# A change to a kernel

A Trainium2 kernel in raw Bass. Each change is traced through the code before it is run; then its result is given, and at the end why.

## The inputs

The reference program's inputs, by name, type and shape:

~~~text
x: float32 [2, 2048, 512]
cond_1024: float32 [2, 512]
L0_cond_Wm: float32 [512, 3072]
L0_cond_bm: float32 [3072]
L0_cond_Lam_re: float32 [128]
L0_cond_Lam_im: float32 [128]
L0_cond_B_re: float32 [128, 512]
L0_cond_B_im: float32 [128, 512]
L0_cond_C_re: float32 [512, 128]
L0_cond_C_im: float32 [512, 128]
L0_cond_D_diag: float32 [512]
L0_cond_log_step: float32 [128]
L0_cond_Wc: float32 [512, 1024]
L0_cond_bc: float32 [1024]
L0_cond_W1: float32 [512, 2048]
L0_cond_b1: float32 [2048]
L0_cond_W2: float32 [2048, 512]
L0_cond_b2: float32 [512]
L1_cond_ln_g: float32 [512]
L1_cond_ln_b: float32 [512]
L1_cond_Wg: float32 [512, 512]
L1_cond_bg: float32 [512]
L1_cond_Wb: float32 [512, 512]
L1_cond_bb: float32 [512]
L1_cond_Wqkv: float32 [1536, 512]
L1_cond_bqkv: float32 [1536]
L1_cond_Wp: float32 [512, 512]
L1_cond_bp: float32 [512]
L1_cond_W1: float32 [2048, 512]
L1_cond_b1: float32 [2048]
L1_cond_W2: float32 [512, 2048]
L1_cond_b2: float32 [512]
~~~

## The kernel

This version passes the check below. Parts that the changes do not touch are left out, as marked.

~~~python
import concourse.bass as bass
from concourse import mybir
from contextlib import ExitStack
B, L, D = 2, 2048, 512
OPERAND_STEP = 128
P = 128
KT = D // P
FF = 2048
FT = FF // P
HEADS, HD = 16, 32
HG = P // HD
NG = HEADS // HG
CH = 512
NCH = L // CH
# ... lines 15 to 60 left out
def prep_stage(nc, sb, sem, psum, a, ident, columns, s5, x, wgb, lent, vec_dram):
# ... lines 62 to 77 left out
    ld_ssm, ld_cond, ld_row, ld_wc, ld_wgb = (sem(f"prep_ld_{n}") for n in ("ssm", "cond", "row", "wc", "wgb"))
# ... lines 79 to 94 left out
    with nc.Block() as block:
        @block.sync
        def _(sp):
            sp.dma_start(cond[:, :], a["cond_1024"]).then_inc(ld_cond, 16)
            for n, name in enumerate(("Lam_re", "Lam_im", "log_step")):
                sp.dma_start(lam[:, n:n + 1], a["L0_cond_" + name].rearrange("(p o) -> p o", o=1)).then_inc(ld_ssm, 16)
            for n, name in enumerate(("B_re", "B_im")):
                sp.dma_start(b_in[:, n, :], a["L0_cond_" + name]).then_inc(ld_ssm, 16)
            for n, name in enumerate(("C_re", "C_im")):
# ... lines 104 to 107 left out
            for b in range(B):
                for at, n, name in ((0, 6, "L0_cond_bm"), (6, 2, "L0_cond_bc"), (8, 1, "L1_cond_bg"), (9, 1, "L1_cond_bb")):
                    sp.dma_start(mod[b:b + 1, at:at + n, :], rows(a[name], n)).then_inc(ld_row, 16)
                for at, name in enumerate(("L1_cond_ln_g", "L1_cond_ln_b")):
                    sp.dma_start(ln_gb[b:b + 1, at:at + 1, :], rows(a[name], 1)).then_inc(ld_row, 16)
            sp.dma_start(wc[:, :, :], a["L0_cond_Wc"].rearrange("(k p) n -> p k n", p=P)).then_inc(ld_wc, 16)
            for n, name in enumerate(("Wg", "Wb")):
# ... lines 115 to 132 left out
        def _(pe):
# ... lines 134 to 145 left out
            for group, first in enumerate(range(0, 10, SIDE)):
                if group == 0:
                    pe.wait_ge(ld_wm[0], 32)
                    pe.wait_ge(ld_wm[1], 32)
                if group == 1:
# ... lines 151 to 157 left out
                if group == 2:
# ... lines 159 to 182 left out
        def _(act):
# ... lines 184 to 189 left out
            for n, times in enumerate((2.0, -2.0)):
# ... lines 191 to 315 left out
def s5_stage(nc, sb, sem, psum, a, ident, columns, s5, x, ahead, w1_stage, y_first, vec_dram, y_dram):
# ... lines 317 to 345 left out
    def sync(sp):
# ... lines 347 to 361 left out
        for piece, tile in enumerate(w1_stage[:2]):
# ... lines 363 to 468 left out
    def vector(dve):
# ... lines 470 to 527 left out
        for c in range(STEPS):
# ... lines 529 to 539 left out
            for n, (v, table) in enumerate(((re, cos), (im, sin), (im, cos), (re, sin))):
                dve.tensor_tensor(prod[:, n, :], v, table[:, :], ALU.mult).then_inc(prod_ready, 1)
            dve.wait_ge(prod_ready, 4 * (c + 1))
            for n, out in enumerate((re, im)):
# ... lines 544 to 548 left out
            for n, (v, table) in enumerate(((re, cos), (im, sin), (im, cos), (re, sin))):
# ... lines 550 to 555 left out
    def gpsimd(pool):
        def turn(c):
            for n, op in enumerate((ALU.add, ALU.subtract)):
# ... lines 559 to 562 left out
        def turn_back(c):
            for n, op in enumerate((ALU.subtract, ALU.add)):
# ... lines 565 to 595 left out
def ffn_stage(nc, sb, sem, psum, a, ident, columns, state_space, ahead, w1_middle, later, stage, y_first, vec_dram, y_dram, z_dram):
# ... lines 597 to 639 left out
    def held(w, p):
        return next((n, pieces.index((w, p))) for n, pieces in enumerate(HELD) if (w, p) in pieces)
# ... lines 642 to 650 left out
        tile, before = held(w, p)
        if before:
            engine.wait_ge(w_ld[tile], 16 * before)
    def wait_split(engine, w, p):
        if (w, p) in LO_DVE:
            engine.wait_ge(wlo_dve, LO_DVE.index((w, p)) * FP + 1)
        else:
            engine.wait_ge(wlo_pool, FP * (POOL.index((w, p)) + 1))
# ... lines 659 to 930 left out
    def gpsimd(pool):
# ... lines 932 to 942 left out
        for n, (w, p) in enumerate(POOL):
# ... lines 944 to 978 left out
def load_max_rows(sp, queries, neg_rows, signal):
    row = queries[3 * HD:3 * HD + 1, :, :].bitcast(F32).rearrange("o h (t r i) -> o (h t) r i", r=4, i=32)
    for r in range(4):
        sp.dma_start(row[:, :, r, :], neg_rows[32 * r:32 * r + HG * TT, :].bitcast(F32)).then_inc(signal, 16)
def qkv_stage(nc, sb, sem, psum, a, ident, columns, feed, ahead, w1_middle, later, wq, rows_0, first, z_dram, sum_dram, q_dram, k_dram, v_dram):
    NC = B * NCH
# ... lines 985 to 1037 left out
    def sync(sp):
        sp.dma_start(bp_all[:, :], a["L1_cond_bp"].rearrange("(o d) -> o d", o=1).broadcast_to((P, D))).then_inc(bp_ld, 16)
        def load_rows(tile, dram, row, part, at, signal):
            src = dram.rearrange("e (g h d) t -> e g d h t", h=HG, d=HD)[part, 0, :, :, at:at + tile.shape[2]]
            sp.dma_start(tile[row * HD:(row + 1) * HD, :, :].bitcast(F32), src).then_inc(signal, 16)
        def step(c, n, nxt, search):
            begins, ends = (isinstance(c, int) and c == at for at in (NCH, NC - 1))
# ... lines 1045 to 1048 left out
            if ends:
                sp.wait_ge(v_ready, TT * (NC - 1))
                for row, part in enumerate((0, 0, 1)):
                    load_rows(first["queries1"], q_dram, row, part, CH, second_ld)
            for m in range(NM):
# ... lines 1054 to 1061 left out
                for part, tile in enumerate((o_hi[m % NO], o_lo[m % NO])):
# ... lines 1063 to 1067 left out
            for t in range(TT):
                if ends and t == 1:
# ... lines 1070 to 1157 left out
    def vector(dve):
# ... lines 1159 to 1180 left out
        def step(c, n, nxt, search):
            todo = [] if search is None else list(range(sum(map(sum, LOOKS[:search])), sum(map(sum, LOOKS[:search + 1]))))
            def find(number):
                for _ in range(number):
                    j = todo.pop(0)
                    kc, qt, h = product(j)
                    at = h * TT + qt
                    dve.wait_ge(max_ready, j + 1)
                    dve.tensor_reduce(first["part_max"][:, at, kc:kc + 1], psum[:, MX[j % 3], :], AX.X, ALU.max).then_inc(max_read, 1)
            for m in range(NM):
                if nxt is not None and m == 2:
                    moments(c + 1, nxt)
                if nxt is not None and m == 3:
                    gather_moments(c + 1)
                if nxt is not None and m == 5:
                    inverse(c + 1)
                if nxt is not None and m == 6:
                    normalise(c + 1, nxt)
                find(0 if search is None else LOOKS[search][m])
                dve.wait_ge(ohi_ready, NM * c + m + 1)
                dve.scalar_tensor_tensor(out=o_lo[m % NO][:, :], in0=psum[:, QK + m % 3, :], scalar=b_col[:, m:m + 1],
                                         in1=o_hi[m % NO][:, :].bitcast(F32), op0=ALU.add, op1=ALU.subtract).then_inc(olo_ready, 1)
            if nxt is None:
                dve.wait_ge(clear, 1)
                dve.wait_ge(max_read, HG * TT * NCH)
                negate_maxima(dve, first, turning, 0, row_ready)
            if nxt is not None:
                split(c + 1, nxt, (0, 1))
            for t in range(TT):
                take_values(c, t)
                if t == 0 and nxt is not None:
                    split(c + 1, nxt, (2, 3))
        dve.sem_inc(norm_ready, 1)
        dve.sem_inc(stat, MOMENT_STEPS)
        dve.sem_inc(ln_chain, INVERSE_STEPS)
        dve.sem_inc(uhi_ready, KT)
        dve.sem_inc(z_ld[0], 16)
        for stored in v_st:
            dve.sem_inc(stored, 16)
        dve.memset(first["maxima"][:, :], 0.0).then_inc(clear, 1)
        dve.wait_ge(consts, 10)
        dve.wait_ge(bv_ready, 1)
        steps(dve, step)
    def gpsimd(pool):
        def set_ones():
            feed["rows_read"](pool)
            pool.wait_ge(biased, 1)
            pool.wait_ge(ulo_ready, KT * (NCH + 1) + U_FREE)
            pool.memset(first["keys"][3 * HD:P, :, :].bitcast(F32), 1.0).then_inc(row_ones, 1)
            for tile in (first["queries"], first["queries1"]):
                pool.memset(tile[3 * HD:P, :, :].bitcast(F32), 0.0).then_inc(row_ones, 1)
            pool.wait_ge(row_ones, 3)
        def add_bias(c, n, rows):
            pool.wait_ge(norm_ready, c + 1)
            for t in range(TT):
                added = pool.tensor_tensor(z[n][:, t, :], rows[:, t, :], bp_all[:, :], ALU.add)
            added.then_inc(biased, 1)
        def split(c, n):
            for k in range(KT):
                pool.wait_ge(uhi_ready, KT * c + k + 1)
                pool.tensor_tensor(u_lo[n][:, k, :], u[k % 2][:, :], u_hi[n][:, k, :].bitcast(F32), ALU.subtract).then_inc(ulo_ready, 1)
        def step(c, n, nxt, search):
            if isinstance(c, int) and c == NCH:
                set_ones()
            if nxt is not None:
                add_bias(c + 1, nxt, z[nxt])
                split(c + 1, nxt)
        pool.wait_ge(bp_ld, 16)
        pool.wait_ge(wt_tp, 3 * KT)
        add_bias(0, 0, rows_0)
        steps(pool, step)
    return {"sync": sync, "tensor": tensor, "scalar": scalar, "vector": vector, "gpsimd": gpsimd}
def attention_stage(nc, sb, sem, psum, a, ident, spare, wp, later, first, q_dram, k_dram, v_dram, att_dram):
    R = 3 * HD
    NKT = L // P
    NKC = L // CH
    BLOCKS = NG * B * NCH
    PAIRS = NKT // 2
    NPROB, NPAIR, NQ = 6, 5, 3
    MAXES = HG * TT * NKC
    UNITS = HG * NKT
    AV_LAG, SUM_LAG = 3, 8
    GROUPS = [tuple(PAIRS * count + p for p in group) for count in range(BLOCKS)
              for group in (((0, 1, 2, 3), (4, 5, 6, 7)) if count < BLOCKS - 1 else ((0, 1), (2, 3), (4, 5), (6, 7)))]
    DIRECT = len(GROUPS) - 2
    OF = {number: g for g, group in enumerate(GROUPS) for number in group}
    FOLDS = {number: n for n, number in enumerate(number for group in GROUPS[:DIRECT] for number in group[1:])}
    RATE, AHEAD, TURN_KT = 4, 20, 12
    FIRST_TURN = 14
    sb("att_pad", [P, OPERAND_STEP - HD])
    keys = [first["keys"]] + [sb(f"keys{b}", [P, HG, L], F32R) for b in range(1, B)]
    queries = [first["queries"], first["queries1"]] + [sb(f"queries{n}", [P, HG, CH], F32R) for n in range(2, NQ)]
    values = [sb(f"values{b}", [P, NKT, P]) for b in range(B)]
    probs = [sb(f"probs{n}", [P, HG, CH]) for n in range(NPROB)]
    pair = [sb(f"pair{n}", [P, HG, CH]) for n in range(NPAIR - 1)] + [spare]
    ones = sb("att_ones", [P, HD])
    part_max, maxima = first["part_max"], first["maxima"]
    rows = sb("att_rows", [HG * TT, P], F32R)
    (o_sum, att), den = first["outs"], sb("den", [P, CH])
    v_st, v_stores = first["v_st"], 16 * ((TT // 2) * B * NCH + 1)
    summed = sb("summed", [P, CH])
    inv = sb("den_inverse", [P, CH // HD])
    att_hi, att_lo = sb("att_hi", [P, CH], F32R), sb("att_lo", [P, CH], F32R)
    k_ld = [[sem(f"k_ld{b}{half}") for half in range(2)] for b in range(B)]
    v_ld = [sem(f"v_ld{b}") for b in range(B)]
    q_ld, row_ld = [sem(f"q_ld{n}") for n in range(NQ)], sem("row_ld")
    att_st, consts = sem("att_st"), sem("att_consts")
    ones_ld, wp_ld, rows_zero = sem("ones_ld"), sem("wp_ld"), sem("queries_rows_zero")
    sc_ready, exp_ready = sem("scores_ready"), sem("exp_ready")
    av_ready, pair_ready, folded, sums_ready = sem("av_ready"), sem("pair_ready"), [sem(f"pairs_folded{n}") for n in range(2)], sem("sums_ready")
    max_ready, max_read, max_final, neg_ready = (sem(n) for n in ("max_ready", "max_read", "max_final", "neg_ready"))
    o_copied, den_turned, att_ready = (sem(n) for n in ("o_copied", "den_turned", "att_ready"))
    inverted, spread = sem("den_inverted"), sem("inverse_spread")
    weighed, att_split, half_made = sem("att_weighed"), sem("att_split"), sem("half_made")
    SC, MX, OUT = 0, 3, 7
    NMX = 4
    def place(count):
        w = count % (B * NCH)
        return w // 2 % B, w // (2 * B) * 2 + w % 2
    def group(count):
        return count // (B * NCH)
    def query_loads(count):
        return 64 * (count // NQ + (1 if count % NQ else 0))
    def searched(tile):
        return min((RATE + 1) * tile, RATE * tile + AHEAD, MAXES * (BLOCKS - 1))
    def fold_wait(engine, n):
        engine.wait_ge(folded[n % 2], 16 * (n // 2 + 1))
    SUMMED_AT = {2 * group[-1] + 1 + SUM_LAG: g for g, group in enumerate(GROUPS[:DIRECT])}
    WP_AT = (BLOCKS - 1) * NKT + 3
    WP_SLOTS = [(MAXES + 1) * (BLOCKS - 1) + k + sum(1 for tile in SUMMED_AT if tile <= WP_AT + k) for k in range(KT)]
    wt_tp, whi_ready, wlo_ready = (sem(f"p_{n}") for n in ("wt_tp", "whi", "wlo"))
    def turn_of(tile):
        if tile == FIRST_TURN:
            return 1
        if tile % NKT == TURN_KT and 1 < tile // NKT + 1 < BLOCKS:
            return tile // NKT + 1
        return None
    def sync(sp):
        def load_keys(g, b, half, n):
            src = k_dram.rearrange("e (g h d) t -> e g d h t", h=HG, d=HD)
            at, n_tok = half * (L // 2), L // 2
            sp.dma_start(keys[b][n * HD:(n + 1) * HD, :, at:at + n_tok].bitcast(F32),
                         src[n % 2, g, :, :, b * L + at:b * L + at + n_tok]).then_inc(k_ld[b][half], 16)
        def load_values(g, b):
            sp.dma_start(values[b][:, :, :],
                         v_dram[b * L:(b + 1) * L, g * P:(g + 1) * P].rearrange("(n p) c -> p n c", p=P)).then_inc(v_ld[b], 16)
        def load_queries(count, row):
            src = q_dram.rearrange("e (g h d) t -> e g d h t", h=HG, d=HD)
            b, chunk = place(count)
            at = b * L + chunk * CH
            sp.dma_start(queries[count % NQ][row * HD:(row + 1) * HD, :, :].bitcast(F32),
                         src[row // 2, group(count), :, :, at:at + CH]).then_inc(q_ld[count % NQ], 16)
        def clear_row(count):
            zero, row = (queries[count % NQ][n:n + 1, :, :].bitcast(F32) for n in (R + 1, R))
            sp.dma_start(row, zero).then_inc(q_ld[count % NQ], 16)
        def load_max_row(count):
            sp.wait_ge(neg_ready, count)
            row = queries[count % NQ][R:R + 1, :, :].bitcast(F32).rearrange("o h (t i) -> o (h t) i", i=P)
            sp.dma_start(row, rows[:, :].bitcast(F32)).then_inc(row_ld, 16)
        def store(count):
            b, chunk = place(count)
            g = group(count)
            sp.wait_ge(att_ready, count + 2)
            for part, tile in enumerate((att_hi, att_lo)):
                sp.dma_start(att_dram[part, g * P:(g + 1) * P, b * L + chunk * CH:b * L + (chunk + 1) * CH],
                             tile[:, :].bitcast(F32)).then_inc(att_st, 16)
        sp.sem_inc(att_st, 32)
        for half in range(2):
            sp.sem_inc(k_ld[0][half], 48)
        sp.sem_inc(q_ld[1], 64)
        for stored in v_st:
            sp.wait_ge(stored, 16 * ((TT // 2) * NCH + 1))
        load_values(0, 0)
        for b in range(1, B):
            sp.dma_start(keys[b][R:P, :, :].bitcast(F32), keys[0][R:P, :, :].bitcast(F32)).then_inc(ones_ld, 16)
        sp.wait_ge(rows_zero, 1)
        for row in range(3):
            load_queries(2, row)
        clear_row(2)
        for half in range(2):
            for n in range(3):
                load_keys(0, 1, half, n)
        for stored in v_st:
            sp.wait_ge(stored, v_stores)
        load_values(0, 1)
        def ends(count):
            return count >= 0 and place(count)[1] == NCH - 1 and group(count) < NG - 1
        def scored(count, tiles):
            sp.wait_ge(sc_ready, UNITS * count + HG * tiles)
        for count in range(BLOCKS):
            b, g = place(count)[0], group(count)
            renewed = count + NQ - 1
            for row in range(3):
                scored(count, 1 + 3 * row)
                if count > 0 and renewed < BLOCKS:
# ... lines 1376 to 1400 stand in the diff
                    sp.dma_start(wp[:, :, :], a["L1_cond_Wp"].rearrange("(m p) k -> p m k", p=P)).then_inc(wp_ld, 16)
                else:
                    sp.wait_ge(wt_tp, KT)
                sp.wait_ge(att_st, 32 * (BLOCKS - B * NCH + B * ahead + 2))
                later["load_result"](sp, 0, ahead)
                if ahead == 0:
                    sp.wait_ge(av_ready, NKT * count)
                    later["load_rows"](sp, 0, 0)
        scored(BLOCKS - 1, NKT)
        store(BLOCKS - 2)
        later["load_rows"](sp, 0, 1)
        later["load_vectors"](sp)
        store(BLOCKS - 1)
    def tensor(pe):
        items = [0]
        def ring_slot():
            number = items[0]
            items[0] += 1
            if number >= NMX:
                pe.wait_ge(max_read, number - NMX + 1)
            return psum[:, MX + number % NMX, :]
        def search(s):
            count, j = s // MAXES + 1, s % MAXES
            kc, qt, h = j // (HG * TT), j // HG % TT, j % HG
            b, _ = place(count)
            if j == 0:
                pe.wait_ge(q_ld[count % NQ], query_loads(count))
            if j in (0, MAXES // 2):
                pe.wait_ge(k_ld[b][2 * j // MAXES], 48 * (group(count) + 1))
            nc.tensor.matmul(ring_slot(), queries[count % NQ][:, h, qt * P:(qt + 1) * P],
                             keys[b][:, h, kc * CH:(kc + 1) * CH], start=True, stop=True).then_inc(max_ready, 1)
        def turn(count):
            pe.wait_ge(max_final, count)
            nc.tensor.transpose(ring_slot()[0:HG * TT, 0:P], maxima[:, 0:HG * TT], ident[:, :]).then_inc(max_ready, 1)
        def score(count, kt, h):
            if kt == 0 and h == 0 and count > 0:
                pe.wait_ge(row_ld, 16 * count)
            unit = UNITS * count + HG * kt + h
            if unit >= 3:
                pe.wait_ge(exp_ready, unit - 2)
            nc.tensor.matmul(psum[:, SC + unit % 3, :], keys[place(count)[0]][:, h, kt * P:(kt + 1) * P],
                             queries[count % NQ][:, h, :], start=True, stop=True).then_inc(sc_ready, 1)
        def weigh(tile):
            count, kt = tile // NKT, tile % NKT
            b, _ = place(count)
            pe.wait_ge(exp_ready, HG * (tile + 1))
            if kt == 0:
                pe.wait_ge(o_copied, count + 1)
                pe.wait_ge(v_ld[b], 16 * (group(count) + 1))
            for h in range(HG):
                mm = nc.tensor.matmul(psum[h * HD:(h + 1) * HD, OUT, :], values[b][:, kt, h * HD:(h + 1) * HD],
                                      probs[tile % NPROB][:, h, :], start=(kt == 0), stop=(kt == NKT - 1))
            mm.then_inc(av_ready, 1)
        def turn_weight(k):
            pe.wait_ge(wp_ld, 16)
            slot = ring_slot()
            for m in range(KT):
                mm = pe.transpose(slot[:, m * P:(m + 1) * P], wp[:, m, k * P:(k + 1) * P], ident[:, :])
            mm.then_inc(wt_tp, 1)
        def total(g):
            first_pair, last_pair = GROUPS[g][0], GROUPS[g][-1]
            if g < DIRECT:
                fold_wait(pe, FOLDS[last_pair])
                addends = [pair[last_pair % NPAIR]]
            elif g == DIRECT:
                pe.wait_ge(pair_ready, last_pair + 1)
                addends = [pair[first_pair % NPAIR], pair[last_pair % NPAIR]]
            else:
                pe.wait_ge(pair_ready, first_pair + 1)
                pe.wait_ge(exp_ready, UNITS * BLOCKS)
                addends = [pair[first_pair % NPAIR], probs[2 * last_pair % NPROB], probs[(2 * last_pair + 1) % NPROB]]
            slot = ring_slot()
            for n, addend in enumerate(addends):
                for h in range(HG):
                    mm = nc.tensor.matmul(slot[h * HD:(h + 1) * HD, :], ones[:, :], addend[:, h, :],
                                          start=(n == 0), stop=(n == len(addends) - 1))
            mm.then_inc(sums_ready, 1)
        for tile in range(BLOCKS * NKT):
            count, kt = tile // NKT, tile % NKT
            found = range(searched(tile), searched(tile + 1))
# ... lines 1481 to 1485 left out
            for h in range(HG):
                score(count, kt, h)
# ... lines 1488 to 1499 left out
        weigh(BLOCKS * NKT - 2)
        total(DIRECT)
        weigh(BLOCKS * NKT - 1)
        total(DIRECT + 1)
    def scalar(act):
# ... lines 1505 to 1516 left out
        for tile in range(BLOCKS * NKT):
            count, kt = tile // NKT, tile % NKT
            if tile >= NPROB:
                act.wait_ge(av_ready, tile - NPROB + 1)
                act.wait_ge(pair_ready, (tile - NPROB) // 2 + 1)
            for h in range(HG):
                unit = HG * tile + h
                act.wait_ge(sc_ready, unit + 1)
                act.activation(probs[tile % NPROB][:, h, :], psum[:, SC + unit % 3, :], ACT.Exp).then_inc(exp_ready, 1)
                if count > 0 and kt == 1 and h == 1:
                    copy_out(count - 1)
                if count > 1 and kt == 3 and h == 1:
                    split_high(count - 2)
            if WP_AT <= tile < WP_AT + KT:
                k = tile - WP_AT
                act.wait_ge(wt_tp, k + 1)
                act.activation(later["wt_hi"][:, k, :], psum[:, MX + WP_SLOTS[k] % NMX, :], ACT.Copy).then_inc(whi_ready, 1)
        split_high(BLOCKS - 2)
        copy_out(BLOCKS - 1)
        split_high(BLOCKS - 1)
    def vector(dve):
        dve.memset(queries[2][R:P, :, :].bitcast(F32), 0.0).then_inc(rows_zero, 1)
        dve.memset(ones[:, :], float(D) ** 0.5).then_inc(consts, 1)
        items, maxed, last_sum = [0], [0], [0]
        def ring_slot():
            items[0] += 1
            return psum[:, MX + (items[0] - 1) % NMX, :]
        def max_slot():
            maxed[0] += 1
            dve.wait_ge(max_ready, maxed[0])
            return ring_slot()
        def find(s):
            count, j = s // MAXES + 1, s % MAXES
            kc, qt, h = j // (HG * TT), j // HG % TT, j % HG
            if j == 0 and count > 1:
                dve.wait_ge(max_final, count - 1)
            dve.tensor_reduce(part_max[:, h * TT + qt, kc:kc + 1], max_slot(), AX.X, ALU.max).then_inc(max_read, 1)
            if j == MAXES - 1:
                dve.wait_ge(max_read, items[0])
                if count > 1:
                    dve.wait_ge(neg_ready, count - 1)
                dve.tensor_reduce(maxima[:, 0:HG * TT], part_max[:, :, :], AX.X, ALU.max).then_inc(max_final, 1)
        def negate(count):
            if count > 1:
                dve.wait_ge(row_ld, 16 * (count - 1))
            dve.tensor_scalar(rows[:, :], max_slot()[0:HG * TT, 0:P], -1.0, None, ALU.mult).then_inc(neg_ready, 1)
            dve.wait_ge(neg_ready, count)
            dve.sem_inc(max_read, 1)
        def gather(g):
            count = GROUPS[g][0] // PAIRS
            dve.wait_ge(sums_ready, g + 1)
            slot = ring_slot()
            if GROUPS[g][0] % PAIRS == 0:
                if count > 0:
                    dve.wait_ge(den_turned, count)
                dve.tensor_copy(summed[:, :], slot).then_inc(max_read, 1)
            else:
                dve.wait_ge(max_read, last_sum[0])
                dve.tensor_tensor(summed[:, :], slot, summed[:, :], ALU.add).then_inc(max_read, 1)
            last_sum[0] = items[0]
        def split_weight(k):
            slot = ring_slot()
            dve.wait_ge(whi_ready, k + 1)
            dve.tensor_tensor(later["wt_lo"][:, k, :], slot, later["wt_hi"][:, k, :].bitcast(F32), ALU.subtract).then_inc(wlo_ready, 1)
            dve.wait_ge(wlo_ready, k + 1)
            dve.sem_inc(max_read, 1)
        def turn_sums(count):
            dve.wait_ge(max_read, last_sum[0])
            dve.wait_ge(att_ready, count + 1)
            if count == 0:
                dve.wait_ge(v_st[1], v_stores)
            dve.transpose(att[:, :], summed[:, :]).then_inc(den_turned, 1)
        def invert(count):
            dve.wait_ge(den_turned, count + 1)
            dve.reciprocal(inv[:, :], att[:, :].rearrange("p (c j) -> p c j", j=HD)[:, :, 0]).then_inc(inverted, 1)
        def spread_inverse(count):
            dve.wait_ge(inverted, count + 1)
            dve.transpose(den[:, :].rearrange("p (c j) -> p c j", j=HD),
                          inv[:, :].unsqueeze(2).broadcast_to((P, CH // HD, HD))).then_inc(spread, 1)
        for tile in range(BLOCKS * NKT):
            count, kt = tile // NKT, tile % NKT
            found = range(searched(tile), searched(tile + 1))
            if turn_of(tile) is not None:
# ... lines 1600 to 1608 stand in the diff
                gather(SUMMED_AT[tile])
            for s in found[2:]:
                find(s)
            if WP_AT <= tile < WP_AT + KT:
                split_weight(tile - WP_AT)
        gather(DIRECT)
        gather(DIRECT + 1)
        turn_sums(BLOCKS - 1)
        invert(BLOCKS - 1)
        spread_inverse(BLOCKS - 1)
    def gpsimd(pool):
        pool.sem_inc(att_ready, 1)
        def normalise(count):
            pool.wait_ge(spread, count + 1)
            pool.wait_ge(o_copied, count + 2)
            pool.tensor_tensor(att[:, :], o_sum[:, :], den[:, :], ALU.mult).then_inc(weighed, 1)
        def split_result(count):
            pool.wait_ge(att_split, count + 1)
            pool.tensor_tensor(att_lo[:, :], att[:, :], att_hi[:, :].bitcast(F32), ALU.subtract).then_inc(att_ready, 1)
        def fold(number):
            n = FOLDS[number]
            pool.wait_ge(pair_ready, number + 1)
            if n > 0 and number - 1 in FOLDS:
                fold_wait(pool, n - 1)
            if n >= 2:
                fold_wait(pool, n - 2)
            pool.dma_start(pair[number % NPAIR][:, :, :], pair[(number - 1) % NPAIR][:, :, :],
                           accum_op=ALU.add).then_inc(folded[n % 2], 16)
        for number in range(PAIRS * BLOCKS - 1):
# ... lines 1638 to 1644 stand in the diff
            if old >= 0 and GROUPS[OF[old]][-1] == old:
                pool.wait_ge(sums_ready, OF[old] + 1)
            elif old >= 0:
                fold_wait(pool, FOLDS[old + 1])
            target, even, odd = pair[number % NPAIR], probs[2 * number % NPROB], probs[(2 * number + 1) % NPROB]
            nth = GROUPS[OF[number]].index(number)
            if nth == 3:
                pool.tensor_tensor(target[:, 0:HG // 2, :], even[:, 0:HG // 2, :], odd[:, 0:HG // 2, :], ALU.add).then_inc(half_made, 1)
                fold(number - 1)
                pool.wait_ge(half_made, OF[number] + 1)
                pool.tensor_tensor(target[:, HG // 2:HG, :], even[:, HG // 2:HG, :], odd[:, HG // 2:HG, :], ALU.add).then_inc(pair_ready, 1)
            else:
                pool.tensor_tensor(target[:, :, :], even[:, :, :], odd[:, :, :], ALU.add).then_inc(pair_ready, 1)
            if nth == 1 and number in FOLDS:
                fold(number)
            if nth == 0 and number > 0 and len(GROUPS[OF[number - 1]]) == 4:
                fold(number - 1)
        split_result(BLOCKS - 2)
        normalise(BLOCKS - 1)
        split_result(BLOCKS - 1)
    def scores_done(engine):
        engine.wait_ge(sc_ready, UNITS * BLOCKS)
    def banks_read(engine):
        engine.wait_ge(max_read, (MAXES + 1) * (BLOCKS - 1) + KT + len(GROUPS))
        engine.wait_ge(o_copied, BLOCKS + 1)
    def weights_ready(engine):
        engine.wait_ge(wlo_ready, KT)
    def stored(engine):
        engine.wait_ge(att_st, 32 * (BLOCKS + 1))
    return {"sync": sync, "tensor": tensor, "scalar": scalar, "vector": vector, "gpsimd": gpsimd, "scores_done": scores_done, "banks_read": banks_read, "weights_ready": weights_ready, "stored": stored}
def project_stage(nc, sb, sem, psum, a, attention, later, vec_dram, att_dram, sum_dram, out):
    wt_hi, wt_lo = (sb(f"wp_{n}", [P, KT, D], F32R) for n in ("hi", "lo"))
    att_hi, att_lo = [sb("p_att_hi0", [P, KT, CH], F32R)], [sb("p_att_lo0", [P, KT, CH], F32R)]
    att_hi.append(sb("p_att_hi1", [P, KT, CH], F32R))
    z_second = sb("p_z1", [P, TT, D])
    sb("p_between", [P, HG * TT * NCH + 3 * 32 + 2 * D + OPERAND_STEP - HD])
    gain = [sb(f"gain{b}", [P, D]) for b in range(B)]
    shift = [sb(f"shift{b}", [P, D]) for b in range(B)]
    slope = [sb(f"p_slope{b}", [P, TT, D]) for b in range(B)]
    h = [sb("p_h0", [P, TT, D])]
    att_lo.append(sb("p_att_lo1", [P, KT, CH], F32R))
    z = [sb("p_z0", [P, TT, D]), z_second]
    h.append(sb("p_h1", [P, TT, D]))
    result = [sb(f"p_result{b}", [P, TT, D]) for b in range(B)]
    stats = sb("p_stats", [P, TT, 6])
    moment = [sb(f"p_moment{b}", [P, TT, 2]) for b in range(B)]
    root, var, square = (sb(f"p_{n}", [P, TT]) for n in ("root", "var", "square"))
    rough, inv = ([sb(f"p_{n}{b}", [P, TT]) for b in range(B)] for n in ("rough", "inv"))
    gain_ld, shift_ld = sem("p_gain_ld"), sem("p_shift_ld")
    att_ld, z_ld, out_st = ([sem(f"p_{n}{b}") for b in range(B)] for n in ("att_ld", "z_ld", "out_st"))
    last_st = [sem(f"p_last_st{t}") for t in range(TT)]
    sum_ready, h_ready, stat, aggregated = (sem(f"p_{n}") for n in ("sum", "h", "stat", "aggregated"))
    var_ready, root_ready, inverse = sem("p_var_ready"), sem("p_root_ready"), sem("p_inverse")
    slope_ready, scaled_ready, moved_ready, result_ready = (sem(f"p_{n}") for n in ("slope", "scaled", "moved", "result"))
    late_ready = sem("p_late")
    H_FREE = B * TT
    INVERSE = 4
    LAST, HALF = B * NCH - 1, TT // 2
    def chunk(dram, i, b):
        return dram[b, i * CH:(i + 1) * CH].rearrange("(t p) d -> p t d", p=P)
    def load_result(sp, i, b):
        for part, tile in enumerate((att_hi[b], att_lo[b])):
            sp.dma_start(tile[:, :, :].bitcast(F32),
                         att_dram[part, :, b * L + i * CH:b * L + (i + 1) * CH].rearrange("(k p) t -> p k t", p=P)).then_inc(att_ld[b], 16)
    def load_rows(sp, i, b):
        sp.dma_start(z[b][:, :, :], chunk(sum_dram, i, b)).then_inc(z_ld[b], 16)
    def load_vectors(sp):
        for b in range(B):
            sp.dma_start(gain[b][:, :], vec_dram[V_GAIN_1, b:b + 1, :].broadcast_to((P, D))).then_inc(gain_ld, 16)
        for b in range(B):
            sp.dma_start(shift[b][:, :], vec_dram[V_SHIFT_1, b:b + 1, :].broadcast_to((P, D))).then_inc(shift_ld, 16)
    later.update(wt_hi=wt_hi, wt_lo=wt_lo, load_result=load_result, load_rows=load_rows, load_vectors=load_vectors)
    def steps(step):
        order = [(i, b) for i in range(NCH) for b in range(B)]
        for previous, at in zip([None] + order, order):
            step(*at, previous)
    def sync(sp):
        def store(i, b):
            sp.wait_ge(result_ready, TT * (B * i + b + 1))
            sp.dma_start(chunk(out, i, b), result[b][:, :, :]).then_inc(out_st[b], 16)
        attention["stored"](sp)
        def step(i, b, previous):
            if i < NCH - 1:
                sp.wait_ge(h_ready, TT * (B * i + b + 1) + H_FREE)
                load_result(sp, i + 1, b)
                load_rows(sp, i + 1, b)
            if previous:
                store(*previous)
        steps(step)
        for t in range(TT):
            if t < HALF:
                sp.wait_ge(result_ready, TT * LAST + t + 1)
            else:
# ... lines 1738 to 2026 left out
~~~

## The check

Each version is built for the chip and then run in the instruction-level simulator with its race detector on. The run must end, and the outputs must be finite and agree with the reference within bounds. A version can fail by a data race, a semaphore race, a deadlock, NaN or inf, wrong values, a read of memory that it has not written, or a refusal by the build. The simulator fills memory that was never written with NaN and refuses most reads of bytes that still belong to an earlier tile. The race detector takes semaphore waits and drains, with what follows from them, as order. Queue order serves between TensorE's matmuls and transposes, except in the row-tile case below; on another engine it does not order a compute instruction's write after an earlier compute instruction's read, whatever the distance. It also counts as data races, when nothing orders them, two engines on one PSUM bank and 32-partition quadrant, reads included; two matmuls from different row tiles of one tiling mode into one bank and quadrant; and two Pool instructions in which different Q7 cores both read or both write the same 16 partitions, the cores being counted from each operand's start partition. A wait on an engine's compute instruction covers its earlier compute instructions. Most reads of SBUF or PSUM bytes last written under another tensor's name are refused, padding included.

## Change 1, to the kernel above

~~~diff
--- before.py
+++ after.py
@@ -1376,25 +1376,33 @@
                     load_queries(renewed, row)
                     if row == 2:
                         clear_row(renewed)
-                if ends(count - 1):
-                    scored(count, 2 + 3 * row)
-                    load_keys(group(count - 1) + 1, place(count - 1)[0], 1, row)
-                if row == 0 and ends(count - 2):
-                    scored(count, 3)
+                if row == 0 and ends(count - 1):
+                    scored(count, 2)
+                    load_keys(group(count - 1) + 1, place(count - 1)[0], 0, 2)
+                if row == 1 and ends(count - 2):
+                    scored(count, 5)
                     sp.wait_ge(av_ready, NKT * (count - 1))
                     load_values(group(count - 2) + 1, place(count - 2)[0])
+            if ends(count - 1):
+                scored(count, 8)
+                load_keys(group(count - 1) + 1, place(count - 1)[0], 1, 0)
             if count > 1:
                 scored(count, 9)
                 store(count - 2)
             if ends(count):
-                for n in range(2):
-                    scored(count, 10 + n)
-                    load_keys(g + 1, b, 0, n)
+                scored(count, 10)
+                load_keys(g + 1, b, 0, 0)
+            if ends(count - 1):
+                scored(count, 11)
+                load_keys(group(count - 1) + 1, place(count - 1)[0], 1, 1)
             if count < BLOCKS - 1:
                 load_max_row(count + 1)
             if ends(count):
                 scored(count, 14)
-                load_keys(g + 1, b, 0, 2)
+                load_keys(g + 1, b, 0, 1)
+            if ends(count - 1):
+                scored(count, 14)
+                load_keys(group(count - 1) + 1, place(count - 1)[0], 1, 2)
             if count >= BLOCKS - B:
                 ahead = count - (BLOCKS - B)
                 if ahead == 0:
@@ -1600,9 +1608,9 @@
                 negate(turn_of(tile))
             for s in found[0:2]:
                 find(s)
-            if count > 0 and kt == 9:
+            if count > 0 and kt == 11:
                 turn_sums(count - 1)
-            if count > 0 and kt == 11:
+            if count > 0 and kt == 13:
                 invert(count - 1)
                 spread_inverse(count - 1)
             if tile in SUMMED_AT:
@@ -1638,7 +1646,7 @@
             count, p = number // PAIRS, number % PAIRS
             if p == 2 and count > 1:
                 split_result(count - 2)
-            if p == 6 and count > 0:
+            if p == 7 and count > 0:
                 normalise(count - 1)
             pool.wait_ge(exp_ready, 2 * HG * (number + 1))
             old = number - NPAIR
~~~

### Trace

1. The diff, in order.
 - Sync, row loop: the six key loads of a finished batch are rescheduled (`keys[b]`, `k_ld[b][half]`), and `load_values` moves from row 0 to row 1 (`values`, `v_ld`).
 - Sync, after the row loop: half 1, row 0 is loaded after `scored(count, 8)`.
 - Sync, `ends(count)`: half 0, row 0 after tile 10 and row 1 after 14. Under `ends(count - 1)`, half 1, row 1 after 11 and row 2 after 14. `load_max_row` sits between them.
 - Vector: `turn_sums(count - 1)` moves from kt 9 to 11 (`summed`, `att`, `den_turned`); `invert` and `spread_inverse` move from 11 to 13 (`inv`, `den`, `inverted`, `spread`).
 - Pool: `normalise(count - 1)` moves from p 6 to p 7 (`att`, `o_sum`, `den`, `weighed`).

2. Constants: HG = 4, NKT = 16, NCH = 4, B = 2, NG = 4, so BLOCKS = 32, PAIRS = 8, UNITS = 64. MAXES = 4·4·4 = 64, taking TT = CH/P = 4. `place` gives, for w = 0..7: (0,0),(0,1),(1,0),(1,1),(0,2),(0,3),(1,2),(1,3). `ends` holds for w = 5 (b 0) and w = 7 (b 1) in groups 0 to 2.

3. Are the key loads complete? For count 5: half 0 gets row 0 at (5,10), row 1 at (5,14) and row 2 at (6,2). Half 1 gets row 0 at (6,8), row 1 at (6,11) and row 2 at (6,14). That is three loads per half, 48 on each semaphore, as `48 * (group(count) + 1)` asks.

4. Does a load overwrite keys still being read? Half 0 is tokens 0 to 1023, score tiles 0 to 7. The load after `scored(5, 10)` waits for sc_ready 64·5 + 40, past tile 7. Half 1 is loaded in block 6, when all of block 5's scores are done. Searches that read `keys[0]` in this group end with s = 319, issued by tile 75, in block 4; a wait on a later matmul covers them. No reader is left behind. For count 7 the same holds one batch later, with loads in blocks 7 and 8.

5. Do the new keys come in time, without a cycle? `searched(tile)` is 4·tile + 20 here. The search for count 8 starts at s = 448, tile 107, block 6 kt 11, and needs half 0, whose last load follows `scored(6, 2)`. It also needs queries 8, whose last row follows `scored(6, 7)`. Half 1 is needed at s = 480, tile 115, block 7 kt 3; its last load follows `scored(6, 14)`. Each issue precedes its need in PE order. For b 1, s = 576 falls at tile 139 (block 8 kt 11) and s = 608 at tile 147 (block 9 kt 3), equally after the loads.

6. Can `load_max_row(7)` now sit behind something that needs it? It follows `scored(6, 11)`; `turn(7)` is at block 6 kt 12, and `row_ld` is needed at block 7 tile 0. PE tiles 0 to 11 of block 6 do not need it. `scored(6, 14)` after it needs `sc_ready` 440 and, through `load_max_row(7)` ahead of it in the queue, `neg_ready` 7, made from the turn at kt 12. No cycle arises.

7. Values: at count 7, row 1, the load waits for `av_ready` 16·6 = 96, all of blocks 0 to 5, the last readers of group 0's `values[0]`. The next reader is block 8, guarded by `v_ld`. This is ordered and in time.

8. Vector at kt 11: `turn_sums(count - 1)` needs the last gather of block count−1. That one sits at tile 2·(8·count − 1) + 1 + 8 = 16·count + 7, so it is before. The next gather into `summed` is at kt 15, waiting for `den_turned` ≥ count. In block 31 the groups are pairs: (248, 249) is gathered at 2·249 + 9 = 507, which is kt 11. There `turn_sums(30)` stands above `gather` in the loop body and raises `den_turned` to 31, just what the gather asks. The collision closes by order within the tile. `att_ready` ≥ count comes from `split_result(count - 2)` at p 2 of the same block.

9. Pool at p 7, middle trip (count 10, number 87): `normalise(9)` waits for `spread` 10, given by Vector at block 10 kt 13. PE and Scalar reach that tile needing pairs only up to (173 − 6)//2 = 83, which is p 3. Pool has made p 6 by then, so no cycle.

10. Pool's first and last trips. With count 0 it is skipped; number 15 gives `normalise(0)`. The loop is `for number in range(PAIRS * BLOCKS - 1)`: range(255), numbers 0 to 254. Number 254 has count 31 and p = 6. Number 255, the only one with count 31 and p 7, is not in the range. Is `normalise(30)` issued elsewhere? The tail is `split_result(BLOCKS - 2)`, `normalise(BLOCKS - 1)`, `split_result(BLOCKS - 1)`: results 30, 31, 31. Under the old `p == 6`, number 254 gave `normalise(30)`; now no line does.

11. What follows? Inside the loop `weighed` is raised by normalise(0) to normalise(29), 30 times. The tail's `split_result(30)` waits for `att_split` 31. That comes from Scalar's `split_high(BLOCKS - 2)`, which reads `att` after the multiply; its body is left out. `weighed` is incremented only in `normalise`, and Scalar's use of `att` needs the Pool product, so a wait for `weighed` ≥ 31 is the natural reading. The 31st increment could come only from `normalise(31)`, queued on Pool behind `split_result(30)`. That in turn needs `spread` 32, behind `turn_sums(31)`, which waits for `att_ready` 32, raised by `split_result(30)`. The ring closes: Scalar waits for `weighed`, Pool for `att_split`, Vector for `att_ready`, and Sync's `store(30)` for `att_ready` 32.

12. Were the hidden body to lack that wait, block 30's `att` would hold transposed sums rather than the weighed result, giving wrong values or a race. Those are the weaker alternatives, since the passing version must order Scalar's read after Pool's write.

13. Weighing: the key, value and Vector moves hold. The lost `normalise(30)` is certain on every schedule, and nothing in the other hunks is met earlier. The forecast is a hang near the end of the attention stage, with Scalar, Pool, Vector and Sync waiting on each other.

Verdict before the run: it deadlocks (chance of passing: 3 in 100).

### Result

The version deadlocked.

~~~text
DeadlockException: Deadlock detected!
simulate(): machine quiescent with 9 timeline(s) still parked — deadlock:
  Core 0: PL waits for ACT, ACT waits for PL.
  The program has branches, so an instruction said to be still to come may never run.
  Core 0: PL is stuck at I-33812 (TensorTensor, kernel.py:1635): att_split (Sem134) is 30 and must be >= 31. ACT I-26893 (Activation, kernel.py:1524) would add 1, but comes 1 instruction after I-26892, where ACT is stuck; 1 more instruction would add to it.
  Core 0: ACT is stuck at I-26892 (EventSemaphore, just before kernel.py:1524): att_weighed (Sem133) is 30 and must be >= 31. PL I-33815 (TensorTensor, kernel.py:1632) would add 1, but comes 2 instructions after I-33812, where PL is stuck.
  Core 0: SP is stuck at I-9763 (DMACopy, kernel.py:1345): att_ready (Sem130) is 31 and must be >= 32. PL I-33812 (TensorTensor, kernel.py:1635) would add 1, but PL is stuck at it; 1 more instruction would add to it.
  Core 0: DVE is stuck at I-31714 (StreamTranspose, kernel.py:1596): att_ready (Sem130) is 31 and must be >= 32. PL I-33812 (TensorTensor, kernel.py:1635) would add 1, but PL is stuck at it; 1 more instruction would add to it.
  Core 0: PE is stuck at I-21205 (EventSemaphore, just before kernel.py:26): o_copied (Sem128) is 32 and must be >= 33. ACT I-26896 (Activation, kernel.py:1520) wou
~~~

## Trying a fix

Steps 10 and 11 found this: number 254 ends the Pool loop at p 6, so `normalise(30)` is never issued. Hence `att_weighed` and `att_split` stand at 30, and `att_ready` at 31. The repair must supply that call before `split_result(BLOCKS - 2)`; the tail suits the later position.

~~~diff
--- before.py
+++ after.py
@@ -1668,4 +1668,5 @@
             if nth == 0 and number > 0 and len(GROUPS[OF[number - 1]]) == 4:
                 fold(number - 1)
+        normalise(BLOCKS - 2)
         split_result(BLOCKS - 2)
         normalise(BLOCKS - 1)
~~~

The tail call raises `weighed` to 31, freeing `split_high(30)` and then `split_result(30)`. It waits for `spread` 31, made at block 31 kt 13; Vector needs no later Pool work for that, and pair 254 is already queued ahead. `den` and `att` are rewritten only after `att_ready` 32. Every other count still normalises once, 32 in all. A race in left-out lines or in the project stage remains the small risk. Chance of passing: 93 in 100.

The patched version passed the check.

The run confirms that the one missing call was what stopped the version; the patched version was not run on a chip. The patch cures the fault and keeps every hunk. `normalise(30)` now stands behind the pair sum of number 254 in the Pool queue; before change 1 it stood ahead of that sum. A guard that also admits number 254 would be another place. The key, value and Vector moves were never tested alone.

## Why change 1 failed

The deciding rule is loop arithmetic in the code: each of the 32 blocks needs one `normalise`, and a guard inside `range(PAIRS * BLOCKS - 1)` reaches the last block only through p 6. Before the change `p == 6` was the last index that all blocks share, which protected the call. A chip would hang too (not run): the Trainium skill's page "Debugging Trainium Hangs" lists unsatisfiable semaphore waits as a cause.

The trace in hindsight. Step 10 decided it, and its count of the loop's last number holds. Step 11 rested on a left-out Scalar wait, taken as "the natural reading"; the message confirms that wait. This also settles step 12: its wrong-values alternative does not arise. Step 1 counts one key load too many as rescheduled: half 0, row 0 is issued after `scored(count, 10)` both before and after the change, so five of the six moved. Nothing in the verdict turns on it. The patched version keeps the key, value and Vector moves, which supports steps 3 to 8.

To carry over. When a once-per-block call moves to a later index inside a loop whose last block is cut short, run the last block by hand and count the calls, tail included, against the waits on their semaphore.
